# A change to a kernel

A Trainium2 kernel in raw Bass. Each change is traced through the code before it is run; then its result is given, and at the end why.

## The inputs

From the reference program:

~~~python
kernel_name = 'mk_conv_preact_d2_conv_nchw256_r4_b4fd0d'
~~~

The reference program's inputs, by name, type and shape:

~~~text
x: float32 [8, 64, 24, 24]
L0_conv_w_off: float32 [128, 64, 3, 3]
L0_conv_gamma: float32 [64]
L0_conv_beta: float32 [64]
L0_conv_w_pw: float32 [64, 64]
L1_conv_w1: float32 [8, 64]
L1_conv_b1: float32 [8]
L1_conv_w2: float32 [64, 8]
L1_conv_b2: float32 [64]
~~~

## The kernel

This version passes the check below. Parts that the changes do not touch are left out, as marked.

~~~python
import concourse.bass as bass
from concourse import mybir
from contextlib import ExitStack
def deform_conv_then_covariance_attention(nc, x, w_off, gamma, beta, w_pw, w1, b1, w2, b2, out):
    f32 = mybir.dt.float32
    i32 = mybir.dt.int32
    u32 = mybir.dt.uint32
    ALU = mybir.AluOpType
    ACT = mybir.ActivationFunctionType
    AXX = mybir.AxisListType.X
    MAX = bass.bass_isa.ReduceOp.max
    P = 128
    B, C, H, W = x.shape
    HID = w1.shape[0]
    T = B // 2
    PIX = H * W
    HH = H // 2
    Q = HH * W
    GR = W + 4
    GN = GR * GR
    GW = GR * (GR + 1)
    MR, MC = HH + 2, W + 2
# ... lines 23 to 31 stand in the diff
    TWO_BITS = 0x40000000
    STATS = 6
    x_pair = x.rearrange("(t par) c h w -> (par c) t (h w)", par=2)
    x_half = x.rearrange("b c (hh r) w -> hh c b (r w)", hh=2)
    out_half = out.rearrange("b c (hh r) w -> hh c b (r w)", hh=2)
    w_off_rows = w_off.rearrange("(c par) i kh kw -> par c (i kh kw)", par=2)
    ctx = ExitStack()
    with ctx:
        def sb(name, shape, dt=f32):
            return ctx.enter_context(nc.sbuf_tensor(name, shape, dt))
        def sem(name):
            return ctx.enter_context(nc.semaphore(name))
        xp_ = sb("x_pairs", [P, T, PIX])
        xh = sb("x_halves", [P, B, Q])
# ... lines 46 to 50 left out
        wpt = sb("w_pw_blocks", [P, P])
# ... lines 52 to 57 left out
        b2s = sb("b2_col", [P, 1])
        ident = sb("ident", [P, P])
# ... lines 60 to 69 stand in the diff
        eps = sb("eps", [P, 1])
        neg1 = sb("minus_one", [P, 1])
# ... lines 72 to 77 left out
        mv1 = sb("gn1_mean_var", [P, T, 2])
# ... lines 79 to 90 left out
        xd = sb("sampled", [P, B, Q])
# ... lines 92 to 118 left out
        mom = sb("bn_moments", [P, 2])
        g2 = sb("bn_channel", [P, 2])
# ... lines 121 to 135 stand in the diff
        S = sb("ns_s", [P, T, C])
        X = sb("ns_u_and_factor", [P, T, 1 + C])
        vv = sb("pooled", [P, 2, T])
        hd = sb("hidden", [HID, 2, T])
        att = sb("attention", [P, B])
        ar = sb("attention_rstd", [P, B])
        s1 = sb("out_scale", [P, B])
        c1 = sb("out_shift", [P, B])
        yo = sb("result", [P, B, Q])
        gmap_d = nc.dram_tensor("gmap_scratch", [B * C, GN], f32).ap()
        off_d = nc.dram_tensor("offset_scratch", [P * B * Q, 2], f32).ap()
        off_dv = off_d.rearrange("(p b q) k -> p b (q k)", p=P, b=B)
# ... lines 148 to 161 stand in the diff
        small_in = sem("small_inputs_in")
        wpn_zero = sem("w_pw_zeroed")
        pool_steps = sem("pool_steps")
        dve_steps = sem("dve_steps")
        act_steps = sem("act_steps")
# ... lines 167 to 171 left out
        wready = sem("weights_ready")
# ... lines 173 to 219 left out
        bn_mv = sem("bn_moments_ready")
        bn_ps = sem("bn_channel_in_psum")
# ... lines 222 to 244 stand in the diff
        q_ok = [sem(f"ns_factor_squared_ready_{k}") for k in range(2)]
        s_ps = sem("ns_next_s_in_psum")
# ... lines 247 to 253 left out
        out_scale_ok = sem("out_scale_ready")
# ... lines 255 to 257 left out
        class Steps:
            def __init__(self, eng, s, base=0, carrier=None):
                self.eng, self.s, self.base, self.n, self.carrier = eng, s, base, 0, carrier
            def then(self, ins):
                self.n = self.n + 1
                ins.then_inc(self.s, 1)
            def wait(self):
                self.eng.wait_ge(self.s, self.base + self.n)
                if self.carrier is not None:
                    self.eng.sem_inc(self.carrier, 1)
            def link(self, ins):
                self.then(ins)
                self.wait()
# ... lines 271 to 275 left out
        def windows(ap, n, step):
            return bass.AP(ap.tensor, ap.offset, [list(ap.ap[0]), [step, n]] + [list(d) for d in ap.ap[1:]])
        def a_level(g):
            t0, t1 = NS_HALF[g]
            return ps[:, Q_BANK[g], 0:(t1 - t0) * (1 + C)].rearrange("p (t c) -> p t c", c=1 + C)
        def b_level(g):
            t0, t1 = NS_HALF[g]
            return ps[:, S_BANK[g], 0:(t1 - t0) * (1 + C)].rearrange("p (t c) -> p t c", c=1 + C)
        def rows(ap):
            return ap.rearrange("p (r k) -> p r k", k=W)
# ... lines 286 to 291 stand in the diff
            sp.dma_start(xp_[:, 0, :], x_pair[:, 0, :]).then_inc(x_in[0], 16)
            sp.wait_ge(x_in[0], 16)
            for t in range(1, T):
                sp.dma_start(xp_[:, t, :], x_pair[:, t, :]).then_inc(x_in[t], 16)
            def copy_half_map(b):
                for hh in range(2):
# ... lines 298 to 317 left out
            for first, end in OUT_GROUPS:
# ... lines 319 to 321 left out
                for hh in range(2):
                    sp.dma_start(out_half[hh][:, first:end, :],
                                 yo[C * hh:C * hh + C, first:end, :]).then_inc(out_done, 16)
# ... lines 325 to 328 left out
        def _(pool):
            steps = Steps(pool, pool_steps)
            nc.gpsimd.memset(gmap[:, :, 0:2 * GR + 2], 0.0).then_inc(maps_zero, 1)
            nc.gpsimd.memset(gmap[:, :, (H + 1) * GR + 2:GW], 0.0).then_inc(maps_zero, 1)
            nc.gpsimd.memset(windows(gmap[:, :, 3 * GR - 2:3 * GR + 2], H - 1, GR), 0.0).then_inc(maps_zero, 1)
            whole = dict(allow_small_or_imprecise_dtypes=True)
            steps.link(nc.gpsimd.iota(iotaq[:], [[1, B * Q]], base=0, channel_multiplier=0, **whole))
            steps.link(nc.gpsimd.iota(iotag[:], [[1, W]], base=1, channel_multiplier=0, **whole))
            steps.link(nc.gpsimd.iota(f_row0[:], [[0, 1]], base=0, channel_multiplier=B * Q, **whole))
            steps.link(nc.gpsimd.iota(rowcol0[:, 1:2], [[0, 1]], base=1, channel_multiplier=0, **whole))
            for hh in range(2):
                half = slice(C * hh, C * hh + C)
# ... lines 341 to 346 stand in the diff
            for hh in range(2):
                half = slice(C * hh, C * hh + C)
                pool.dma_start(wpn[half, half], w_pw).then_inc(small_in, 16)
                pool.dma_start(w1n[:, hh, :], w1).then_inc(small_in, 16)
                pool.dma_start(w2n[half, :], w2).then_inc(small_in, 16)
                pool.dma_start(gb[half, 0:1], gamma.rearrange("(c k) -> c k", k=1)).then_inc(small_in, 16)
                pool.dma_start(gb[half, 1:2], beta.rearrange("(c k) -> c k", k=1)).then_inc(small_in, 16)
                pool.dma_start(b2s[half, :], b2.rearrange("(c k) -> c k", k=1)).then_inc(small_in, 16)
            pool.dma_start(b1s[:], b1.rearrange("(c k) -> c k", k=1)).then_inc(small_in, 16)
            pool.wait_ge(conv_ok, B - 1)
            for hh in range(2):
                pool.dma_start(xh[C * hh:C * hh + C], x_half[hh]).then_inc(xh_in, 16)
# ... lines 359 to 371 left out
            ch, at, q, row = (slp[:, j:j + 1] for j in range(4))
# ... lines 373 to 395 left out
        def _(act):
# ... lines 397 to 401 left out
            def normalised(b):
                t, src = b // 2, slice(C * (b % 2), C * (b % 2) + C)
# ... lines 404 to 443 left out
            nc.scalar.copy(wt[:, 3:6, :].rearrange("p a n -> p (a n)"), ps[:, 6, 0:3 * P]).then_inc(singles_ok, 1)
# ... lines 445 to 464 left out
            nc.scalar.activation(signs[:], excess[:], ACT.Sign, accum_out=counts[:, 0:1])
            act.wait_ge(wtrans, 3)
# ... lines 467 to 487 stand in the diff
            nc.scalar.activation(bnv[:, 0:1], bnv[:, 0:1], ACT.Sqrt, bias=eps[:], scale=-1.0).then_inc(bn_sd, 1)
            act.wait_ge(bn_ok, 1)
            for b in range(0, B, 2):
# ... lines 491 to 517 stand in the diff
            for k in range(ITERS - 1):
                act.wait_ge(q_ps, 2 * k + 2)
                nc.scalar.copy(X[:, T // 2:T], a_level(1)).then_inc(q_ok[1], 1)
                for g, (t0, t1) in enumerate(NS_HALF):
                    if k < ITERS - 2:
                        act.wait_ge(t_ok, 2 * k + g + 3)
# ... lines 524 to 529 stand in the diff
            act.wait_ge(att_ps, 1)
            nc.scalar.activation(att[:].rearrange("p (t par) -> p par t", par=2),
                                 pstat[:, 320:320 + B].rearrange("p (a n) -> p a n", a=2), ACT.Sigmoid,
                                 bias=b2s[:]).then_inc(att_ok, 1)
            act.wait_ge(out_scale_ok, 1)
            for b in range(OUT_SPLIT, B):
                nc.scalar.activation(yo[:, b, :], x1[:, b, :], ACT.Identity, bias=c1[:, b:b + 1],
                                     scale=s1[:, b:b + 1]).then_inc(yo_ok[1], 1)
        @block.tensor
        def _(pe):
            mm = nc.tensor.matmul
            def stay_busy(n, bank):
                for _ in range(n):
                    mm(ps[:, bank, 0:P], ident[:], ident[:], start=True, stop=True)
            def gn1_group(g, t0, t1):
# ... lines 545 to 547 left out
                mm(pstat[:, 2 * t0:2 * t0 + n], pairm[:], rhs, start=True, stop=True).then_inc(gn1_ps, 1)
# ... lines 549 to 559 left out
            for at, (first, second) in enumerate(((0, 3), (1, 4), (2, 5), (6, 6), (7, 7), (8, 8))):
                tap_to(lower, 5 + at // 3, at % 3, first)
                last = tap_to(upper, 5 + at // 3, at % 3, second)
                if at % 3 == 2:
                    last.then_inc(wtrans, 1)
            def conv(b, par, between=None):
# ... lines 566 to 571 left out
                def tile(par_out, chunk, rows, slot, first, start, stop):
                    out = slice(C * par_out, C * par_out + C)
                    at = first + 2 * GR * (NP * chunk + 1 - par_out)
# ... lines 575 to 583 left out
                for kx in range(3):
                    for par_out in range(2):
                        for chunk in range(2):
                            last = tile(par_out, chunk, slice(C * chunk, C * chunk + C), 3 + kx,
                                        (2 - chunk) * GR + kx + 2, start=False, stop=(kx == 2))
                last.then_inc(conv_ok, 1)
# ... lines 590 to 594 left out
            pe.wait_ge(small_in, 16 * 13)
# ... lines 596 to 603 stand in the diff
            last.then_inc(places_ps, 1)
            pe.wait_ge(wready, 1)
            pe.wait_ge(counts_ok, 1)
# ... lines 607 to 677 stand in the diff
                    for par in range(2):
                        h = slice(C * par, C * par + C)
# ... lines 680 to 692 stand in the diff
                    if k == 1:
                        pe.wait_ge(u_ok, g + 1)
                    products(g, a_level(g), factor, with_u).then_inc(q_ps, 1)
                for g in range(2):
                    pe.wait_ge(q_ok[g], k + 1)
                    if k:
                        pe.wait_ge(s_ok, 2 * k + g - 1)
# ... lines 700 to 706 stand in the diff
                    last = mm(pstat[h, 216 + t:217 + t], factor[h, t], X[h, t, 0:1], start=True, stop=True)
            last.then_inc(vec_ps, 1)
            pe.wait_ge(vec_ok, 1)
            mm(pstat[0:HID, 256:256 + B], w1t[:], vv[:].rearrange("p a n -> p (a n)"), start=True,
# ... lines 711 to 715 left out
        def _(dve):
            v = nc.vector
            steps = Steps(dve, dve_steps)
            link, then, wait = steps.link, steps.then, steps.wait
            v.memset(ones[:], 1.0).then_inc(ones_ok, 1)
            for j in range(32):
                last = v.memset(lane[:, j:j + 1], float(j))
# ... lines 723 to 725 left out
            wait()
            link(v.transpose(lanet[:], lane[:]))
            for q in range(0, P, 32):
                blk = slice(q, q + 32)
                last = v.tensor_tensor(ident[blk, blk], lane[blk], lanet[blk], ALU.is_equal)
            last.then_inc(consts, 1)
# ... lines 732 to 737 left out
            def over(m, k):
                g = m[:].rearrange("p (g k) -> p g k", k=k)
# ... lines 740 to 756 stand in the diff
                    for k in range(2):
                        then(v.bn_stats(st1[:, t, k, :], xp_[:, t, Q * k:Q * k + Q]))
                wait()
                for t in range(t0, t1):
                    last = v.bn_aggr(mv1[:, t, :], st1[:, t].rearrange("p a n -> p (a n)"))
                last.then_inc(gn1_mv, 1)
            def gn1_scale(g, t0, t1):
# ... lines 764 to 768 left out
                v.scalar_tensor_tensor(v1[:, t0:t1], view[:, :, 1], 0.5, dev, ALU.mult, ALU.add).then_inc(gn1_v, 1)
# ... lines 770 to 777 left out
            v.tensor_scalar(interior(0, C, 1, 2), xp_[0:C, 0, :].rearrange("p (r k) -> p r k", k=W), r1[0:C, 0:1],
                            nb1[0:C, 0:1], ALU.mult, ALU.add).then_inc(first_shift_ok, 1)
            dve.wait_ge(wtrans, 1)
            v.tensor_copy(wt[:, 0:3, :].rearrange("p a n -> p (a n)"), ps[:, 5, 0:3 * P]).then_inc(pairs_ok, 1)
            later_constants()
            gn1_mean_var(1, T)
            def differences(b, par):
                dve.wait_ge(half_map_in[b], 32)
                v.tensor_tensor(dx[:, par], hmap[:, b, :, 1:MC], hmap[:, b, :, 0:MC - 1],
                                ALU.subtract).then_inc(dx_ok, 1)
            def image_step(b, par, ahead=True, current=True, before=True, between=None):
# ... lines 789 to 812 left out
                if current:
# ... lines 814 to 820 left out
                    v.tensor_tensor(h[:, 0:2], h[:, 0:2], windows(off[:, b, :, 1], 2, 0), ALU.mult).then_inc(along, 1)
                if before:
                    dve.wait_ge(across, 2 * b)
                    v.tensor_tensor(xd[:, b - 1], vd[:], g[:, 1], ALU.add).then_inc(image_done, 1)
                if current:
                    dve.wait_ge(along, 4 * b + 2)
                    v.tensor_tensor(rows(h[:, 1]), rows(h[:, 1]), hmap[:, b, 1:1 + HH, 1:1 + W],
                                    ALU.add).then_inc(along, 1)
                    dve.wait_ge(chosen, 2 * b + 2)
                    v.tensor_tensor(h[:, 0], h[:, 0], mrow[:, par], ALU.add).then_inc(along, 1)
# ... lines 831 to 835 left out
            def locate_slot():
# ... lines 837 to 845 left out
                then(v.tensor_scalar(chans, chans, float(C * (B - 1)), None, ALU.min))
                link(v.tensor_scalar(place, place, float(Q - 1), None, ALU.min))
                v.scalar_tensor_tensor(gidx[:, 1:2], in_seven, chans, chan[:], ALU.max, ALU.add).then_inc(rows_ok, 1)
                then(v.tensor_scalar(at_seven, code, float(B * Q - 1), None, ALU.min))
                link(v.scalar_tensor_tensor(at_first, chans, float(Q) / C, place, ALU.mult, ALU.add))
# ... lines 851 to 859 stand in the diff
            image_step(B - 1, 1, ahead=False, between=locate_slot)
# ... lines 861 to 868 left out
            at, row, col, img, rr = (sl[:, j:j + 1] for j in range(5))
            def find_slot(steps):
                link, then = steps.link, steps.then
# ... lines 872 to 876 left out
                v.scalar_tensor_tensor(gidx[:, 1:2], img, float(C), chan[:], ALU.mult, ALU.add).then_inc(rows_ok, 1)
# ... lines 878 to 881 left out
            def sample_slot(n, steps):
# ... lines 883 to 886 left out
                for k in range(2):
                    last = v.tensor_scalar(tent[:, k, :], iotag[:], slr[:, k:k + 1], None, ALU.subtract)
# ... lines 889 to 894 left out
                link(v.tensor_tensor(inner, inner, tent[:, 1:2, :].broadcast_to([P, H, W]), ALU.mult))
                link(v.reduce_sum(slrow[:], inner, AXX))
                link(v.scalar_tensor_tensor(spare[:, 0:W], slrow[:], 1.0, tent[:, 0, :], ALU.mult, ALU.mult,
# ... lines 898 to 903 stand in the diff
                first = Steps(dve, after_steps)
# ... lines 905 to 909 left out
                v.reduce_sum(count[:], yof, AXX).then_inc(count_ok, 1)
# ... lines 911 to 931 left out
            link, then, wait = late.link, late.then, late.wait
# ... lines 933 to 941 left out
            v.tensor_tensor(mom[:, 0:1], mom[:, 0:1], slval[:], ALU.add)
            v.scalar_tensor_tensor(mom[:, 1:2], slval[:], slval[:], mom[:, 1:2], ALU.mult, ALU.add).then_inc(bn_mv, 1)
            def put_slot(b0, b1):
                v.copy_predicated(xd[:, b0:b1].rearrange("p b q -> p (b q)"),
                                  mask[:, b0:b1].rearrange("p b q -> p (b q)").bitcast(i32),
# ... lines 947 to 953 stand in the diff
            dve.wait_ge(bn_sd, 1)
            link(v.reciprocal(bnv[:, 1:2], bnv[:, 0:1]))
            link(v.tensor_tensor(bnv[:, 1:2], bnv[:, 1:2], gb[:, 0:1], ALU.mult))
# ... lines 957 to 1027 stand in the diff
                v.tensor_copy(X[:, t0:t1], a_level(0)).then_inc(q_ok[0], 1)
                for g, (t0, t1) in enumerate(NS_HALF):
                    dve.wait_ge(s_ps, 2 * k + g + 1)
                    v.scalar_tensor_tensor(X[:, t0:t1, 1:1 + C], b_level(g)[:, :, 1:1 + C], -0.5,
                                           windows(id15[:], t1 - t0, 0), ALU.mult, ALU.add).then_inc(t_ok, 1)
                    if k == 0:
                        v.tensor_copy(X[:, t0:t1, 0], b_level(g)[:, :, 0]).then_inc(u_ok, 1)
            dve.wait_ge(vec_ps, 1)
            dve.wait_ge(sn_ok, 1)
            for par in range(2):
                h = slice(C * par, C * par + C)
# ... lines 1039 to 1049 stand in the diff
                                ALU.add).then_inc(yo_ok[0], 1)
_INS = ['x', 'L0_conv_w_off', 'L0_conv_gamma', 'L0_conv_beta', 'L0_conv_w_pw',
# ... lines 1052 to 1070 left out
~~~

## The check

Each version is built for the chip and then run in the instruction-level simulator with its race detector on. The run must end, and the outputs must be finite and agree with the reference within bounds. A version can fail by a data race, a semaphore race, a deadlock, NaN or inf, wrong values, a read of memory that it has not written, or a refusal by the build. The simulator fills memory that was never written with NaN and refuses most reads of bytes that still belong to an earlier tile.

## Change 1, to the kernel above

~~~diff
--- before.py
+++ after.py
@@ -23,9 +23,9 @@
     NP = HH // 2
     BANK = 512
     TP = Q // 3
+    CHUNKS = 3 * B
     MAGIC = 1.5 * 2.0 ** 23
     ITERS = 5
-    G2 = B // 2
     OUT_GROUPS = ((0, 3), (3, B))
     OUT_SPLIT = 5
     EPS = 1e-5
@@ -60,10 +60,9 @@
         lane = sb("lane", [P, 32])
         lanet = sb("lane_of_partition", [P, 32])
         pairm = sb("sum_of_group_pair", [P, P])
-        halfm = sb("mean_of_halves", [P, P])
-        halfd = sb("deviation_from_halves", [P, P])
-        quadm = sb("mean_of_group_halves", [P, P])
-        quadd = sb("deviation_from_group_halves", [P, P])
+        halfs = sb("sum_of_halves", [P, P])
+        blockones = sb("ones_per_image", [P, P])
+        wst = sb("w_pw_stacked", [P, C])
         ones = sb("ones", [P, P])
         id64 = sb("ident_per_image", [P, C])
         id15 = sb("ident_times_1_5", [P, C])
@@ -121,15 +120,21 @@
         bnv = sb("bn_scalars", [P, 4])
         xr = sb("relu_out", [P, B, Q])
         x1 = sb("x1", [P, B, Q])
-        st3 = sb("gn2_stats", [P, B, 6])
-        mv3 = sb("gn2_mean_var", [P, B, 2])
-        g3 = sb("gn2_group", [P, 3, B, 2])
-        q3 = sb("gn2_second_moment", [P, B])
-        r3 = sb("gn2_rstd", [P, B])
-        nc3 = sb("gn2_center", [P, B])
-        xn = sb("centered", [P, B, Q])
-        xt = sb("centered_t", [TP, T, 3, 2, 2, C])
-        dg = sb("second_moment_share", [P, B])
+        xmean = sb("minus_x_mean", [P, B])
+        xt = sb("x1_t", [TP, CHUNKS, P])
+        rsum = sb("relu_sums", [P, B])
+        srn = sb("sum_rows", [B, C])
+        sapart = sb("sum_rows_apart", [B, B, C])
+        mc = sb("x1_mean", [P, T])
+        dev2 = sb("mean_deviation_squared", [P, T])
+        dprod = sb("diagonal_products", [P, T, C])
+        dsum = sb("second_moments", [P, T])
+        q3 = sb("gn2_moment", [P, T])
+        v3 = sb("gn2_var", [P, T])
+        sd3 = sb("gn2_std", [P, T])
+        rhs3 = sb("rstd_diagonals_and_shares", [P, T * C + T])
+        vals = sb("rstd_and_mean_offset", [P, 2, T])
+        nat = sb("rstd_and_mean_offset_per_half", [P, 2, B])
         tr = sb("trace", [P, T])
         rtr = sb("one_over_trace", [P, T])
         snorm = sb("sqrt_norm", [P, T])
@@ -148,14 +153,15 @@
         ps = ctx.enter_context(nc.psum_tensor("ps", [P, 8, BANK], f32))
         pstat = ps[:, 4, :]
         NS_HALF = ((0, T // 2), (T // 2, T))
-        Q_BANK, S_BANK = (0, 3), (1, 2)
-        X1_BANK = (0, 1, 2, 3, 5, 6, 7, 0)
-        X1_ACT = (0, 4, 5, 6)
-        COV_BANK = (7, 3)
-        pcov = [ps[:, bank, 0:T // 2 * P].rearrange("p (t c) -> p t c", c=P) for bank in COV_BANK]
+        Q_BANK, S_BANK = (2, 3), (6, 7)
+        XT_BANK = (0, 1, 2, 3, 5, 6)
+        XT_ACT = (1, 3, 5)
+        NAT_GROUPS = ((0, 5), (5, 10), (10, 15), (15, 18), (18, 21), (21, 24))
+        NAT_BANK = (5, 0, 1, 5, 0, 1)
+        pcov = ps[:, 7, 0:T * C].rearrange("p (t c) -> p t c", c=C)
+        prow = ps[:, 3, 0:T * C].rearrange("p (t c) -> p t c", c=C)
+        ptrace = ps[:, 3, T * C:T * C + T]
         places = pstat[:, 224:224 + Q]
-        var3 = pstat[:, 128:128 + B]
-        stat3 = pstat[:, 64:64 + 6 * B].rearrange("p (m b k) -> p m b k", m=3, b=B)
         x_in = [sem(f"x_tile_in_{t}") for t in range(T)]
         xh_in = sem("x_halves_in")
         w_in = sem("w_off_in")
@@ -222,23 +228,31 @@
         bn_v = sem("bn_var_ready")
         bn_sd = sem("bn_std_ready")
         bn_ok = sem("bn_scale_ready")
+        halfs_ok = sem("sum_of_halves_ready")
+        mean_ps = sem("x_mean_in_psum")
+        xc_ok = sem("x_centered")
         xr_ok = sem("relu_out_ready")
-        pw_ok = sem("pointwise_in_psum")
-        x1_stats_ok = sem("x1_statistics_taken")
-        x1_early = sem("x1_copied_by_act")
-        x1_late = sem("x1_copied_by_dve")
-        gn2_mv = sem("gn2_mean_var_ready")
-        gn2_ps = sem("gn2_group_in_psum")
-        gn2_q = sem("gn2_second_moment_ready")
+        wst_ok = sem("w_pw_stacked_ready")
+        pw_ok = sem("x1_t_in_psum")
+        xt_act = sem("x1_t_copied_by_act")
+        xt_dve = sem("x1_t_copied_by_dve")
+        rs_ok = sem("relu_sums_ready")
+        sums_ps = sem("x1_sums_in_psum")
+        apart_ok = sem("sum_rows_apart_ready")
+        mc_ok = sem("x1_mean_ready")
+        gm_ps = sem("group_mean_in_psum")
+        dev_ok = sem("mean_deviation_ready")
+        cov_ps = sem("cov_in_psum")
+        gn2_q = sem("gn2_moment_ready")
         gn2_vps = sem("gn2_var_in_psum")
         gn2_sd = sem("gn2_std_ready")
-        xn_ok = sem("centered_ready")
-        xt_ps = sem("centered_t_in_psum")
-        xt_ok = sem("centered_t_ready")
-        cov_ps = sem("cov_in_psum")
-        dg_ok = sem("second_moment_shares_ready")
+        rhs3_ok = sem("rstd_diagonals_ready")
+        row_ps = sem("rstd_rows_in_psum")
         rtr_ok = sem("traces_ready")
-        tr_ps = sem("trace_in_psum")
+        nat_ps = sem("x1_in_psum")
+        nat_ok = sem("x1_ready")
+        vals_ps = sem("rstd_per_half_in_psum")
+        vals_ok = sem("rstd_per_half_ready")
         sn_ok = sem("sqrt_norm_ready")
         t_ok = sem("ns_factor_ready")
         q_ps = sem("ns_factor_squared_in_psum")
@@ -286,6 +300,11 @@
         def rows3(ap):
             return ap.rearrange("p d (r k) -> p d r k", k=W)
         chans, place, in_seven, at_seven, at_first, code = (found[:, j:j + 1] for j in range(6))
+        xhf, xrf, x1f = (ap[:].rearrange("p b q -> p (b q)") for ap in (xh, xr, x1))
+        def x_chunk(n):
+            return ps[0:TP, XT_BANK[n // 4], P * (n % 4):P * (n % 4) + P]
+        def xt_group(g):
+            return xt[:, 4 * g:4 * g + 4, :].rearrange("p n c -> p (n c)"), ps[0:TP, XT_BANK[g], 0:4 * P]
         block = ctx.enter_context(nc.Block())
         @block.sync
         def _(sp):
@@ -341,6 +360,9 @@
                 steps.link(nc.gpsimd.iota(chan[half], [[0, 1]], base=0, channel_multiplier=1, **whole))
                 steps.link(nc.gpsimd.iota(rowcol0[half, 0:1], [[0, 1]], base=1 + HH * hh, channel_multiplier=0,
                                           **whole))
+            steps.link(nc.gpsimd.memset(blockones[:], 0.0))
+            for par in range(2):
+                steps.link(nc.gpsimd.memset(blockones[C * par:C * par + C, C * par:C * par + C], 1.0))
             steps.link(nc.gpsimd.iota(weight64[:], [[C, B]], base=0, channel_multiplier=0, **whole))
             pool.sem_inc(positions_ok, 1)
             pool.wait_ge(wpn_zero, 1)
@@ -467,21 +489,33 @@
             nc.scalar.copy(wpt[:], ps[:, 7, 0:P])
             nc.scalar.copy(w1t[:], ps[:, 7, P:P + HID])
             nc.scalar.copy(w2t[:], ps[0:HID, 7, 2 * P:3 * P]).then_inc(wready, 1)
+            act.wait_ge(mean_ps, 2)
+            nc.scalar.activation(xmean[:].rearrange("p (t par) -> p par t", par=2),
+                                 ps[:, 5, 0:B].rearrange("p (par t) -> p par t", par=2), ACT.Identity,
+                                 scale=-1.0).then_inc(act_steps, 1)
+            act.wait_ge(act_steps, 1)
+            act.wait_ge(xh_in, 32)
+            def center_x(b):
+                nc.scalar.activation(xh[:, b], xh[:, b], ACT.Identity, bias=xmean[:, b:b + 1]).then_inc(xc_ok, 1)
+            for b in range(4):
+                center_x(b)
             act.wait_ge(places_ps, 1)
             act.wait_ge(rows_ok, 1)
             nc.scalar.activation(xr[:, 0], places, ACT.Sign, accum_out=counts[:, 1:2])
             nc.scalar.activation(xr[:, 1], mask[:, B - 1], ACT.Sign, accum_out=counts[:, 2:3]).then_inc(counts_ok, 1)
             def sum_of_squares(g, b0, b1):
                 act.wait_ge(zeroed, g + 1)
-                nc.scalar.activation(xn[:, b0:b1], xd[:, b0:b1], ACT.Square,
+                nc.scalar.activation(x1[:, b0:b1], xd[:, b0:b1], ACT.Square,
                                      accum_out=sums[:, g, 1:2]).then_inc(sums_ok, 1)
             sum_of_squares(0, 0, STATS)
+            for b in range(4, B):
+                center_x(b)
             act.wait_ge(positions_ok, 1)
             act.wait_ge(slot_rc_ok, 1)
             for k in range(2):
                 last = nc.scalar.activation(stent[:, k], iotag[:], ACT.Abs, bias=slrc[:, k:k + 1], scale=-1.0)
             last.then_inc(act_steps, 1)
-            act.wait_ge(act_steps, 1)
+            act.wait_ge(act_steps, 2)
             nc.scalar.activation(stent[:], stent[:], ACT.Relu, bias=1.0, scale=-1.0).then_inc(tents_ok, 1)
             sum_of_squares(1, STATS, B)
             act.wait_ge(bn_v, 1)
@@ -491,27 +525,17 @@
                 act.wait_ge(slot_put, b // 2 + 2)
                 nc.scalar.activation(xr[:, b:b + 2, :], xd[:, b:b + 2, :], ACT.Relu, bias=bnv[:, 3:4],
                                      scale=bnv[:, 1:2]).then_inc(xr_ok, 1)
-            def copy_x1(b):
-                act.wait_ge(x1_stats_ok, b + 1)
-                nc.scalar.copy(x1[:, b], ps[:, X1_BANK[b], 0:Q]).then_inc(x1_early, 1)
-            def gn2_std(g):
-                half = slice(G2 * g, G2 * g + G2)
-                act.wait_ge(gn2_vps, g + 1)
-                nc.scalar.activation(q3[:, half], var3[:, half], ACT.Sqrt, bias=eps[:]).then_inc(gn2_sd, 1)
-            def copy_transposed(b):
-                act.wait_ge(xt_ps, b + 1)
-                nc.scalar.copy(xt[:, b // 2, :, :, b % 2, :].rearrange("p a h c -> p (a h) c"),
-                               ps[0:TP, 5 + b % 2, 0:3 * P].rearrange("p (a c) -> p a c", c=C)).then_inc(xt_ok, 1)
-            for b in X1_ACT[:2]:
-                copy_x1(b)
-            gn2_std(0)
-            for b in X1_ACT[2:]:
-                copy_x1(b)
-            for b in range(G2):
-                copy_transposed(b)
-            gn2_std(1)
-            for b in range(G2, B):
-                copy_transposed(b)
+            for g in XT_ACT:
+                act.wait_ge(pw_ok, g + 1)
+                nc.scalar.copy(*xt_group(g)).then_inc(xt_act, 1)
+            def copy_natural(j):
+                n0, n1 = NAT_GROUPS[j]
+                act.wait_ge(nat_ps, j + 1)
+                nc.scalar.copy(x1f[:, TP * n0:TP * n1], ps[:, NAT_BANK[j], 0:TP * (n1 - n0)]).then_inc(nat_ok, 1)
+            act.wait_ge(gn2_vps, 1)
+            nc.scalar.activation(sd3[:], pstat[:, 48:48 + T], ACT.Sqrt, bias=eps[:], scale=0.5).then_inc(gn2_sd, 1)
+            for j in range(3):
+                copy_natural(j)
             act.wait_ge(rtr_ok, 1)
             nc.scalar.activation(snorm[:], tr[:], ACT.Sqrt, scale=1.0 / PIX).then_inc(sn_ok, 1)
             nc.scalar.preload_act_table(ACT.Sigmoid)
@@ -524,6 +548,13 @@
                         if k == 0:
                             act.wait_ge(u_ok, g + 1)
                         nc.scalar.copy(S[:, t0:t1], b_level(g)[:, :, 1:1 + C]).then_inc(s_ok, 1)
+                if k < 3:
+                    copy_natural(3 + k)
+                if k == 2:
+                    act.wait_ge(vals_ps, 2)
+                    nc.scalar.copy(nat[:].rearrange("p k (t par) -> p par k t", par=2),
+                                   pstat[:, 128:128 + 2 * B].rearrange("p (par k t) -> p par k t", par=2,
+                                                                       k=2)).then_inc(vals_ok, 1)
             act.wait_ge(hid_ps, 1)
             nc.scalar.activation(hd[:], pstat[0:HID, 256:256 + B].rearrange("p (a n) -> p a n", a=2), ACT.Relu,
                                  bias=b1s[:]).then_inc(hid_ok, 1)
@@ -596,8 +627,22 @@
             nc.tensor.transpose(ps[:, 7, 0:P], wpn[:], ident[:])
             nc.tensor.transpose(ps[:, 7, P:P + HID], w1n[:].rearrange("p a n -> p (a n)"), ident[0:HID, 0:HID])
             nc.tensor.transpose(ps[0:HID, 7, 2 * P:3 * P], w2n[:], ident[:]).then_inc(wtrans, 1)
-            def start_x1(b):
-                mm(ps[:, X1_BANK[b], 0:Q], ident[:], xh[:, b, :], start=True, stop=False)
+            pe.wait_ge(halfs_ok, 1)
+            for par in range(2):
+                h = slice(C * par, C * par + C)
+                if par:
+                    pe.wait_ge(mean_ps, par)
+                mm(ps[:, 5, T * par:T * par + T], halfs[h, :], mv1[h, :, 0], start=True,
+                   stop=True).then_inc(mean_ps, 1)
+            def start_chunk(n):
+                pe.wait_ge(xc_ok, n // 3 + 1)
+                mm(x_chunk(n), xhf[:, TP * n:TP * n + TP], ident[:], start=(n % 4 == 0), stop=False)
+            def finish_group(g):
+                for n in range(4 * g, 4 * g + 4):
+                    pe.wait_ge(xr_ok, n // 6 + 1)
+                    last = mm(x_chunk(n), xrf[:, TP * n:TP * n + TP], wpt[:], start=False, stop=(n % 4 == 3))
+                last.then_inc(pw_ok, 1)
+            pe.wait_ge(mean_ps, 2)
             for b in range(B - 1):
                 pe.wait_ge(mask_ok, b + 1)
                 last = mm(places, ident[:], mask[:, b, :], start=(b == 0), stop=(b == B - 2))
@@ -607,71 +652,65 @@
             for k in range(3):
                 last = mm(ps[0:1, 7, 0:P], counts[:, k:k + 1], ident[:], start=(k == 0), stop=(k == 2))
             last.then_inc(counts_ps, 1)
-            pe.wait_ge(xh_in, 32)
             pe.wait_ge(off_ok, B)
-            for b in range(B - 2):
-                start_x1(b)
+            for n in range(12):
+                start_chunk(n)
             pe.wait_ge(most_ok, 1)
             pe.wait_ge(slot_off_in, 16)
-            stay_busy(10, 7)
+            for n in range(12, CHUNKS):
+                start_chunk(n)
             pe.wait_ge(bn_mv, 1)
-            mm(pstat[:, 32:34], halfm[:], mom[:], start=True, stop=True).then_inc(bn_ps, 1)
-            stay_busy(10, 7)
-            start_x1(B - 2)
-            def pointwise(b):
-                pe.wait_ge(xr_ok, b // 2 + 1)
-                mm(ps[:, X1_BANK[b], 0:Q], wpt[:], xr[:, b, :], start=False, stop=True).then_inc(pw_ok, 1)
-            def gn2_group(g):
-                pe.wait_ge(gn2_mv, g + 1)
-                rhs = mv3[:, G2 * g:G2 * g + G2, :].rearrange("p b k -> p (b k)")
-                for k, mat in enumerate((quadm, quadd, halfm)):
-                    at = 64 + 2 * B * k + 2 * G2 * g
-                    last = mm(pstat[:, at:at + 2 * G2], mat[:], rhs, start=True, stop=True)
-                last.then_inc(gn2_ps, 1)
-            def gn2_var(g):
-                pe.wait_ge(gn2_q, g + 1)
-                half = slice(G2 * g, G2 * g + G2)
-                mm(var3[:, half], quadm[:], q3[:, half], start=True, stop=True).then_inc(gn2_vps, 1)
-            def transposes(b):
-                pe.wait_ge(xn_ok, b + 1)
-                if b >= 2:
-                    pe.wait_ge(xt_ok, b - 1)
-                else:
-                    pe.wait_ge(x1_early, X1_ACT.index(X1_BANK.index(5 + b)) + 1)
-                for k in range(3):
-                    last = nc.tensor.transpose(ps[0:TP, 5 + b % 2, P * k:P * k + P],
-                                               xn[:, b, TP * k:TP * k + TP], ident[:])
-                last.then_inc(xt_ps, 1)
+            mm(pstat[:, 32:34], halfs[:], mom[:], start=True, stop=True).then_inc(bn_ps, 1)
+            stay_busy(6, 7)
             def covariance(t):
-                pe.wait_ge(xt_ok, 2 * t + 2)
-                if t == T // 2:
-                    pe.wait_ge(x1_late, X1_BANK.index(COV_BANK[1]))
-                if t == 0:
-                    pe.wait_ge(x1_early, X1_ACT.index(X1_BANK.index(7)) + 1)
+                group = (6 * t + 5) // 4
+                pe.wait_ge(xt_act, sum(g <= group for g in XT_ACT))
+                pe.wait_ge(xt_dve, sum(g <= group for g in range(len(XT_BANK)) if g not in XT_ACT))
                 for k in range(3):
                     for hh in range(2):
-                        m = xt[:, t, k, hh].rearrange("p a c -> p (a c)")
-                        last = mm(pcov[t // (T // 2)][:, t % (T // 2)], m, m, start=(k == 0 and hh == 0), stop=(k == 2 and hh == 1))
-                last.then_inc(cov_ps, 1)
-            for b in range(G2 + 2):
-                pointwise(b)
-            gn2_group(0)
-            pointwise(B - 2)
-            gn2_var(0)
-            pe.wait_ge(x1_early, 1)
-            start_x1(B - 1)
-            pointwise(B - 1)
-            pe.wait_ge(x1_early, 2)
-            stay_busy(5, 5)
-            pe.wait_ge(gn2_sd, 1)
-            gn2_group(1)
-            for b in range(G2):
-                transposes(b)
-            pe.wait_ge(x1_early, len(X1_ACT))
-            stay_busy(2, 7)
-            gn2_var(1)
+                        for par in range(2):
+                            m = xt[:, 6 * t + 3 * par + k, C * hh:C * hh + C]
+                            mm(pcov[C * par:C * par + C, t], m, m, start=(t == 0 and k == 0 and hh == 0), stop=False)
+            def remove_means(t):
+                pe.wait_ge(apart_ok, 1)
+                for par in range(2):
+                    last = mm(pcov[C * par:C * par + C, t], sapart[:, 2 * t + par], srn[:], start=False, stop=(t == T - 1))
+                return last
+            def natural(j):
+                if j >= 3:
+                    pe.wait_ge(nat_ok, j - 2)
+                n0, n1 = NAT_GROUPS[j]
+                for n in range(n0, n1):
+                    last = nc.tensor.transpose(ps[:, NAT_BANK[j], TP * (n - n0):TP * (n - n0) + TP], xt[:, n],
+                                               ident[0:TP, 0:TP])
+                last.then_inc(nat_ps, 1)
+            for g in range(3):
+                finish_group(g)
             covariance(0)
+            finish_group(3)
+            finish_group(4)
             covariance(1)
+            finish_group(5)
+            covariance(2)
+            pe.wait_ge(wst_ok, 1)
+            pe.wait_ge(rs_ok, T)
+            mm(pstat[0:B, 64:64 + C], rsum[:], wst[:], start=True, stop=True)
+            for par in range(2):
+                last = mm(pstat[C * par:C * par + C, 52:52 + T], wst[:], rsum[:, par:B:2], start=True, stop=True)
+            last.then_inc(sums_ps, 1)
+            covariance(3)
+            pe.wait_ge(mc_ok, 1)
+            mm(pstat[:, 56:56 + T], pairm[:], mc[:], start=True, stop=True).then_inc(gm_ps, 1)
+            for t in range(T):
+                last = remove_means(t)
+            last.then_inc(cov_ps, 1)
+            natural(0)
+            pe.wait_ge(gn2_q, 1)
+            mm(pstat[:, 48:48 + T], pairm[:], q3[:], start=True, stop=True).then_inc(gn2_vps, 1)
+            natural(1)
+            pe.wait_ge(rhs3_ok, 1)
+            mm(ps[:, 3, 0:T * C + T], blockones[:], rhs3[:], start=True, stop=True).then_inc(row_ps, 1)
+            natural(2)
             def products(g, out, left, right):
                 t0, t1 = NS_HALF[g]
                 for t in range(t0, t1):
@@ -680,13 +719,6 @@
                         last = mm(out[h, t - t0], left[h, t], right[h, t], start=True, stop=True)
                 return last
             factor, square, with_u = X[:, :, 1:1 + C], X[:, :, 1:1 + C], X[:]
-            for b in range(G2, B):
-                transposes(b)
-            pe.wait_ge(dg_ok, 1)
-            mm(pstat[:, 192:192 + B], ones[:], dg[:], start=True, stop=True).then_inc(tr_ps, 1)
-            covariance(T - 2)
-            covariance(T - 1)
-            pe.wait_ge(x1_late, G2)
             for k in range(ITERS - 1):
                 for g in range(2):
                     pe.wait_ge(t_ok, 2 * k + g + 1)
@@ -700,7 +732,16 @@
                         products(g, b_level(g)[:, :, 1:1 + C], S, square).then_inc(s_ps, 1)
                     else:
                         products(g, b_level(g), S, with_u).then_inc(s_ps, 1)
+                if k < 3:
+                    natural(3 + k)
+                if k < 2:
+                    h = slice(C * k, C * k + C)
+                    if k:
+                        pe.wait_ge(vals_ps, k)
+                    mm(pstat[:, 128 + B * k:128 + B * k + B], halfs[h, :], vals[h].rearrange("p k t -> p (k t)"),
+                       start=True, stop=True).then_inc(vals_ps, 1)
             pe.wait_ge(t_ok, 2 * ITERS)
+            pe.wait_ge(vals_ok, 1)
             for t in range(T):
                 for par in range(2):
                     h = slice(C * par, C * par + C)
@@ -740,17 +781,15 @@
                 return [g[:, :, j:j + 1].broadcast_to([P, P // k, k]) for j in range(k)]
             dve.wait_ge(consts, 1)
             v.tensor_tensor(pairm[:].rearrange("p (g k) -> p g k", k=2), *over(ident, 2), ALU.add).then_inc(mats, 1)
-            def late_constants():
+            def sum_of_halves():
                 idh = ident[:].rearrange("p (h c) -> p h c", h=2)
                 h0, h1 = (idh[:, j:j + 1, :].broadcast_to([P, 2, C]) for j in range(2))
-                then(v.tensor_tensor(halfm[:].rearrange("p (h c) -> p h c", h=2), h0, h1, ALU.add))
+                v.tensor_tensor(halfs[:].rearrange("p (h c) -> p h c", h=2), h0, h1, ALU.add).then_inc(halfs_ok, 1)
+            def late_constants():
                 link(v.tensor_tensor(id64[:], ident[:, 0:C], ident[:, C:P], ALU.add))
-                link(v.tensor_tensor(quadm[:].rearrange("p (g k) -> p g k", k=2), *over(halfm, 2), ALU.add))
-                then(v.tensor_scalar(halfm[:], halfm[:], 0.5, None, ALU.mult))
                 then(v.tensor_scalar(id15[:], id64[:], 1.5, None, ALU.mult))
-                link(v.tensor_scalar(quadm[:], quadm[:], 0.25, None, ALU.mult))
-                v.tensor_tensor(halfd[:], ident[:], halfm[:], ALU.subtract)
-                then(v.tensor_tensor(quadd[:], ident[:], quadm[:], ALU.subtract))
+                dve.wait_ge(wready, 1)
+                v.tensor_tensor(wst[:], wpt[:, 0:C], wpt[:, C:P], ALU.add).then_inc(wst_ok, 1)
             def gn1_mean_var(t0, t1):
                 for t in range(t0, t1):
                     dve.wait_ge(x_in[t], 16)
@@ -851,9 +890,9 @@
                 v.scalar_tensor_tensor(gidx[:, 0:1], at_seven, at_first, f_row0[:], ALU.max, ALU.add).then_inc(rows_ok, 1)
                 zero_far(0, 0, STATS)
             differences(0, 0)
+            sum_of_halves()
             gn1_scale(2, 1, T)
             differences(1, 1)
-            late_constants()
             image_step(0, 0, ahead=False, before=False)
             for b in range(1, B - 1):
                 image_step(b, b % 2)
@@ -898,6 +937,7 @@
                                             accum_out=slval[:]))
             dve.wait_ge(counts_ps, 1)
             v.reduce_max(most[:], ps[0:1, 7, 0:P], AXX).then_inc(most_ok, 1)
+            late_constants()
             dve.wait_ge(most_ok, 1)
             more = v.value_load(most[0:1, :].bitcast(i32))
             with v.If(more > TWO_BITS):
@@ -947,7 +987,7 @@
                                   slval[:].broadcast_to([P, (b1 - b0) * Q])).then_inc(slot_put, 1)
             put_slot(0, 1)
             dve.wait_ge(bn_ps, 1)
-            link(v.tensor_scalar(g2[:], pstat[:, 32:34], -1.0 / (B * Q), None, ALU.mult))
+            link(v.tensor_scalar(g2[:], pstat[:, 32:34], -0.5 / (B * Q), None, ALU.mult))
             v.scalar_tensor_tensor(bnv[:, 0:1], g2[:, 0:1], g2[:, 0:1], g2[:, 1:2], ALU.mult,
                                    ALU.add).then_inc(bn_v, 1)
             put_slot(1, 2)
@@ -957,71 +997,52 @@
             v.scalar_tensor_tensor(bnv[:, 3:4], g2[:, 0:1], bnv[:, 1:2], gb[:, 1:2], ALU.mult, ALU.add).then_inc(bn_ok, 1)
             for b in range(2, B, 2):
                 put_slot(b, b + 2)
-            def x1_stats(b):
-                dve.wait_ge(pw_ok, b + 1)
-                v.bn_stats(st3[:, b, :], ps[:, X1_BANK[b], 0:Q]).then_inc(x1_stats_ok, 1)
-            def gn2_mean_var(g):
-                dve.wait_ge(x1_stats_ok, G2 * g + G2)
-                for b in range(G2 * g, G2 * g + G2):
-                    last = v.bn_aggr(mv3[:, b], st3[:, b])
-                last.then_inc(gn2_mv, 1)
-            def gn2_second(g):
-                half = slice(G2 * g, G2 * g + G2)
-                dve.wait_ge(gn2_ps, g + 1)
-                link(v.tensor_copy(g3[:, :, half, :], stat3[:, :, half, :]))
-                link(v.tensor_tensor(q3[:, half], g3[:, 1, half, 0], g3[:, 1, half, 0], ALU.mult))
-                v.tensor_tensor(q3[:, half], q3[:, half], mv3[:, half, 1], ALU.add).then_inc(gn2_q, 1)
-            def center(g):
-                half = slice(G2 * g, G2 * g + G2)
-                dve.wait_ge(gn2_sd, g + 1)
-                link(v.reciprocal(r3[:, half], q3[:, half]))
-                link(v.scalar_tensor_tensor(nc3[:, half], g3[:, 2, half, 0], -1.0, r3[:, half], ALU.mult, ALU.mult))
-                for b in range(G2 * g, G2 * g + G2):
-                    if b in X1_ACT:
-                        dve.wait_ge(x1_early, X1_ACT.index(b) + 1)
-                        src = x1[:, b]
-                    else:
-                        src = ps[:, X1_BANK[b], 0:Q]
-                    v.tensor_scalar(xn[:, b], src, r3[:, b:b + 1], nc3[:, b:b + 1], ALU.mult,
-                                    ALU.add).then_inc(xn_ok, 1)
-            def copy_x1(b):
-                v.tensor_copy(x1[:, b], ps[:, X1_BANK[b], 0:Q]).then_inc(x1_late, 1)
-            for b in range(G2):
-                x1_stats(b)
-            gn2_mean_var(0)
-            x1_stats(G2)
-            gn2_second(0)
-            x1_stats(G2 + 1)
-            x1_stats(G2 + 2)
-            x1_stats(G2 + 3)
-            gn2_mean_var(1)
-            center(0)
-            gn2_second(1)
-            for b in range(1, G2):
-                copy_x1(b)
-            center(1)
-            copy_x1(B - 1)
-            link(v.tensor_tensor(dg[:], mv3[:, :, 0], g3[:, 2, :, 0], ALU.subtract))
-            link(v.tensor_tensor(dg[:], dg[:], dg[:], ALU.mult))
-            link(v.tensor_tensor(dg[:], dg[:], mv3[:, :, 1], ALU.add))
-            link(v.tensor_tensor(dg[:], dg[:], r3[:], ALU.mult))
-            v.tensor_tensor(dg[:], dg[:], r3[:], ALU.mult).then_inc(dg_ok, 1)
-            dve.wait_ge(tr_ps, 1)
-            for par in range(2):
-                h = slice(C * par, C * par + C)
-                trace = pstat[h, 192:192 + B].rearrange("p (t a) -> p a t", a=2)[:, par]
-                link(v.tensor_scalar(tr[h], trace, float(Q), None, ALU.mult))
-            v.reciprocal(rtr[:], tr[:]).then_inc(rtr_ok, 1)
-            dve.wait_ge(rtr_ok, 1)
-            for g, (t0, t1) in enumerate(NS_HALF):
-                dve.wait_ge(cov_ps, t1)
-                for par in range(2):
-                    h = slice(C * par, C * par + C)
-                    last = v.tensor_tensor(S[h, t0:t1], pcov[g][h, :, h],
-                                           rtr[h, t0:t1].unsqueeze(2).broadcast_to([C, t1 - t0, C]), ALU.mult)
-                link(last)
+            def copy_group(g):
+                dve.wait_ge(pw_ok, g + 1)
+                v.tensor_copy(*xt_group(g)).then_inc(xt_dve, 1)
+            def relu_sums(j):
+                dve.wait_ge(xr_ok, j + 1)
+                v.reduce_sum(rsum[:, 2 * j:2 * j + 2], xr[:, 2 * j:2 * j + 2], AXX).then_inc(rs_ok, 1)
+            copy_group(0)
+            relu_sums(0)
+            relu_sums(1)
+            copy_group(2)
+            relu_sums(2)
+            copy_group(4)
+            relu_sums(3)
+            dve.wait_ge(sums_ps, 1)
+            srow = pstat[0:B, 64:64 + C]
+            v.tensor_scalar(srn[:], srow, -1.0 / PIX, None, ALU.mult)
+            v.tensor_tensor(sapart[:], windows(srow, B, 0), ident[0:B, 0:B].unsqueeze(2).broadcast_to([B, B, C]),
+                            ALU.mult).then_inc(apart_ok, 1)
+            link(v.scalar_tensor_tensor(mc[:], pstat[:, 52:52 + T], 1.0 / PIX, mv1[:, :, 0], ALU.mult, ALU.add))
+            dve.sem_inc(mc_ok, 1)
+            dve.wait_ge(gm_ps, 1)
+            gm2 = pstat[:, 56:56 + T]
+            then(v.scalar_tensor_tensor(vals[:, 1], gm2, -0.5, mv1[:, :, 0], ALU.mult, ALU.add))
+            link(v.scalar_tensor_tensor(mc[:], gm2, -0.5, mc[:], ALU.mult, ALU.add))
+            then(v.tensor_tensor(dev2[:], mc[:], mc[:], ALU.mult))
+            dve.wait_ge(cov_ps, 1)
+            link(v.tensor_tensor(dprod[:], pcov, windows(id64[:], T, 0), ALU.mult))
+            link(v.reduce_sum(dsum[:], dprod[:], AXX))
+            v.scalar_tensor_tensor(q3[:], dsum[:], 1.0 / PIX, dev2[:], ALU.mult, ALU.add).then_inc(gn2_q, 1)
+            dve.wait_ge(gn2_vps, 1)
+            dve.wait_ge(gn2_sd, 1)
+            link(v.reciprocal(vals[:, 0], sd3[:]))
+            then(v.tensor_tensor(rhs3[:, 0:T * C].rearrange("p (t c) -> p t c", c=C), windows(id64[:], T, 0),
+                                 vals[:, 0].unsqueeze(2).broadcast_to([P, T, C]), ALU.mult))
+            link(v.tensor_tensor(v3[:], vals[:, 0], vals[:, 0], ALU.mult))
+            v.tensor_tensor(rhs3[:, T * C:T * C + T], dsum[:], v3[:], ALU.mult).then_inc(rhs3_ok, 1)
+            then(v.tensor_tensor(dprod[:], pcov, vals[:, 0].unsqueeze(2).broadcast_to([P, T, C]), ALU.mult))
+            dve.wait_ge(row_ps, 1)
+            link(v.reciprocal(rtr[:], ptrace))
+            for t0, t1 in NS_HALF:
+                for t in range(t0, t1):
+                    then(v.scalar_tensor_tensor(S[:, t], dprod[:, t], rtr[:, t:t + 1], prow[:, t], ALU.mult, ALU.mult))
+                wait()
                 v.scalar_tensor_tensor(X[:, t0:t1, 1:1 + C], S[:, t0:t1], -0.5, windows(id15[:], t1 - t0, 0), ALU.mult,
                                        ALU.add).then_inc(t_ok, 1)
+            v.tensor_copy(tr[:], ptrace).then_inc(rtr_ok, 1)
             for k in range(ITERS - 1):
                 t0, t1 = NS_HALF[0]
                 dve.wait_ge(q_ps, 2 * k + 1)
@@ -1039,11 +1060,14 @@
                 last = v.scalar_tensor_tensor(vv[h, par, :], pstat[h, 216:216 + T], 1.0 / C, snorm[h], ALU.mult,
                                               ALU.mult)
             last.then_inc(vec_ok, 1)
-            dve.wait_ge(x1_early, len(X1_ACT))
+            dve.wait_ge(nat_ok, len(NAT_GROUPS))
+            dve.wait_ge(vals_ok, 1)
             dve.wait_ge(att_ok, 1)
-            link(v.tensor_tensor(ar[:], att[:], r3[:], ALU.mult))
+            link(v.tensor_tensor(ar[:], att[:], nat[:, 0], ALU.mult))
+            then(v.tensor_tensor(c1[:], ar[:], nat[:, 1], ALU.mult))
             v.tensor_scalar(s1[:], ar[:], 1.0, None, ALU.add)
-            v.scalar_tensor_tensor(c1[:], g3[:, 0, :, 0], -1.0, ar[:], ALU.mult, ALU.mult).then_inc(out_scale_ok, 1)
+            wait()
+            v.tensor_tensor(c1[:], c1[:], xmean[:], ALU.subtract).then_inc(out_scale_ok, 1)
             dve.wait_ge(out_scale_ok, 1)
             for b in range(OUT_SPLIT):
                 v.tensor_scalar(yo[:, b], x1[:, b], s1[:, b:b + 1], c1[:, b:b + 1], ALU.mult,
~~~

### Trace

1. Hunks in order.
- Constants: `CHUNKS = 3 * B`; `G2` goes.
- SBUF: `halfm/halfd/quadm/quadd`, `xn` and the gn2 tiles go; `halfs`, `blockones`, `wst`, `xmean`, `xt` [TP,24,P], `sapart`, `dprod`, `rhs3`, `vals`, `nat` arrive.
- PSUM map: Q_BANK (2,3), S_BANK (6,7), XT_BANK (0,1,2,3,5,6), NAT_BANK (5,0,1,5,0,1), `pcov` bank 7, `prow` and `ptrace` bank 3.
- Semaphores replaced; helpers `x_chunk`, `xt_group`.
- Pool: three memsets of `blockones`.
- ACT: `xmean`, in-place `center_x`, scratch `xn`→`x1`, `act_steps` 1→2, copies of x1_t, std, natural copies, `nat`.
- PE: mean matmuls, chunks, covariance, `remove_means`, `natural`, rows in bank 3, `vals` matmuls.
- DVE: `sum_of_halves`, moved `late_constants`, scale -0.5, new statistics and NS start, `tr` copy, final scale.

2. Sizes. Eight entries in the old `X1_BANK` fit B=8, T=4. `places` starts at 224 in a 512-column bank, so Q≤288; Q=288 gives TP=96 with three chunks per image. A natural group is at most 5·96=480 columns. SBUF gives back `xn` (9216 bytes) and 2048 bytes of matrices, more than `sapart` 2048, `dprod` 1024, `rhs3` 1040, the two new matrices 1024 and `wst` 256 take. Space closes.

3. Mean. `halfs[h, :]` against `mv1[h, :, 0]` puts image 2t+par in column T·par+t. The two matmuls use different row tiles in bank 5; `pe.wait_ge(mean_ps, par)` separates them. ACT reads after `mean_ps` 2. The next PE write of bank 5 is chunk 16, which waits `xc_ok` 6, after the ACT read. `act_steps` is 1 after `xmean` and 2 after the tents, matching the two waits. Who last read bank 5 before the mean matmul lies partly in left-out conv lines; nothing is concluded from them.

4. Chunks. `start=(n % 4 == 0)` clears the bank's bits over the 96 partitions (Trainium skill, PSUM page: `first_mm` clears bits of the bank by quadrant, and a write onto a clear bit overwrites). Chunks 1, 2, 3 overwrite on first contact, and `finish_group` then adds. Chunk 0 waits `xc_ok` 1; 11 waits 4; 12 waits 5; 23 waits 8. Does ACT reach center 4 to 7 without PE? It needs `zeroed` 1 from DVE's `locate_slot`, so there is no cycle. `xr_ok`: chunk 0→1, 12→3, 23→4. Sound.

5. Covariance waits. Group index for t=0..3 is 1,2,4,5; `xt_act` waits 1,1,2,3 and `xt_dve` waits 1,2,3,3. DVE copies 0,2,4 on `pw_ok` 1,3,5; ACT copies 1,3,5 on 2,4,6. PE runs groups 0–2, cov 0, 3–4, cov 1, 5, cov 2: every wait is met by an earlier group. The first write of each column tile of bank 7 has start=True at t=0; other t regions find clear bits. `stay_busy(6, 7)` comes before it, and DVE's read of counts in bank 7 precedes `bn_mv`.

6. Means. `srn` is -s/PIX and `sapart` is s on its own row, so K=8 matmuls subtract s sᵀ/PIX. `windows(srow, B, 0)` is the only PSUM input of its instruction. Bank 4: sums, then `mc_ok` before the gm matmul, `gn2_q` before the variance matmul; ACT's std read precedes `rhs3_ok`. The `vals` matmuls are separated by `vals_ps`, and `vals_ok` precedes the 216 columns. Closed.

7. Constants. `late_constants` now runs just after `most_ok`, before `link` is rebound to `late`. It waits `wready` before reading `wpt`. Is `blockones` ordered before PE reads it? Pool links the memsets, then raises `positions_ok`; ACT waits that before the tents, whose result passes through `tents_ok` to the statistics. The chain appears to reach PE, though DVE's tents wait is left out.

8. Arithmetic. `halfs` is twice the old `halfm`, matched by -0.5. Variance is 0.5 times the pair sum of dsum/PIX + dev². Result: s1·(x-centred x1) + ar·(m−g) + m, which is `c1 - xmean` with `xmean` = -m. Values agree.

9. Natural. natural(0) writes bank 5 after `xt_dve` 3, (1) bank 0, (2) bank 1, all evacuated. natural(3..5) wait `nat_ok` 1..3. ACT copies 3+k after its k-th S work; PE issues them after k's products. No cycle.

10. Bank 3. PE writes `ps[:, 3, 0:T * C + T]`, 260 columns; group 3's ACT copy was waited for in covariance(3). DVE reads `ptrace` in the reciprocal and `prow[:, t]` in the S products. First half: after `wait()`, X raises `t_ok` to 1. PE's k=0, g=0 writes `a_level(0)` in bank 2 while DVE reads `prow` for the second half from bank 3. Different banks, closed.

11. Second half: S for t=2,3, `wait()`, X raises `t_ok` to 2. Next on DVE is `v.tensor_copy(tr[:], ptrace).then_inc(rtr_ok, 1)`, which still reads bank 3, columns 256:260, all 128 partitions. PE at k=0, g=1 does `pe.wait_ge(t_ok, 2 * k + g + 1)`, value 2, then `products(g, a_level(g), factor, with_u)`. `a_level(1)` is `Q_BANK[1]` = 3, columns 0:130.

Is there an order between them? PE's other wait there is `u_ok`, only for k == 1. `rtr_ok` is awaited by ACT alone, and ACT gates PE only later through `q_ok`. `t_ok` 2 comes from the instruction before the copy, so it does not cover it.

Does disjointness of columns help? The Trainium skill's PSUM page says TensorE writing and VectorE reading one bank × quadrant at once is a collision even at disjoint columns, and that ordering must be by bank. All four quadrants are shared here. The timing is also tight: PE has only four 64-wide products of g=0 to finish before it sits on `t_ok` 2, and the same event lets DVE move on to the copy.

12. Does the kernel rely on bank-level order elsewhere? ACT waits `u_ok` before reading `b_level(g)` because DVE reads the same bank, a read against a read. The bank is treated there as the unit of conflict.

13. Remaining places. `b_level(1)` is bank 7, where DVE read `pcov`; `dprod` completed before `t_ok` 2. `nat` and `snorm` have their waits. No deadlock appears. The single firm fault is the late `ptrace` read in bank 3 against PE's `a_level(1)` write: nothing orders the two, and both are released at the same moment. The forecast is a PSUM bank conflict at the start of the NS iterations, before any output is compared.

Verdict before the run: it fails with a data race (chance of passing: 13 in 100).

### Result

The version failed with a data race.

~~~text
PsumBankConflict: PSUM bank conflict (core 0): PE WRITE(ps) and the earlier DVE READ(ps) both use PSUM bank 3, partitions 0-31, and nothing orders them: the earlier instruction is DVE instruction #219 and engine PE is only synchronized with DVE instructions through #218.
Prior Instruction I-1560 : DVE TensorCopy out=[dt.float32@trace_set:[[4, 128], [1, 4]]] in=[dt.float32@ps_set+1792:[[4096, 128], [1, 4]]]  update:S[traces_ready]++1
Current Instruction I-925 :  PE Matmult wait:S[ns_factor_ready]>=2 out=[dt.float32@ps_set+1536:[[4096, 64], [1, 65]]] in=[dt.float32@ns_u_and_factor_set+130:[[260, 64], [1, 65]], dt.float32@ns_u_and_factor_set+131:[[260, 64], [1, 64]]] start_tensor_calc=True stop_tensor_calc=True tile_size=(64, 64) tile_position=(0, 0) 
~~~

## Trying a fix

Step 11 found this fault. DVE instruction #219, I-1560, is the `tr` copy reading bank 3 at columns 256 to 259; #218 is the X write raising `t_ok` to 2. PE's I-925, waiting `ns_factor_ready` >= 2, writes `a_level(1)` there, at column 0. The copy must precede that increment.

~~~diff
--- before.py
+++ after.py
@@ -1037,4 +1037,5 @@
             dve.wait_ge(row_ps, 1)
             link(v.reciprocal(rtr[:], ptrace))
+            v.tensor_copy(tr[:], ptrace).then_inc(rtr_ok, 1)
             for t0, t1 in NS_HALF:
                 for t in range(t0, t1):
@@ -1043,5 +1044,4 @@
                 v.scalar_tensor_tensor(X[:, t0:t1, 1:1 + C], S[:, t0:t1], -0.5, windows(id15[:], t1 - t0, 0), ALU.mult,
                                        ALU.add).then_inc(t_ok, 1)
-            v.tensor_copy(tr[:], ptrace).then_inc(rtr_ok, 1)
             for k in range(ITERS - 1):
                 t0, t1 = NS_HALF[0]
~~~

With the copy beside the reciprocal, every DVE read of bank 3 precedes the second `t_ok` increment, which PE awaits before writing `a_level(1)`. `rtr_ok` still rises once, `steps` counts are unchanged, and `row_ps` already covers the data. ACT only gets its trace earlier. The remaining risk is a fault in the iterations, natural copies or final scale, none of which the failing run need have reached; their printed waits and arithmetic appear sound. Chance of passing: 84 in 100.

The patched version passed the check.

The pass, in the simulator and not on a chip, confirms that moving the copy orders its read before the second `t_ok` increment. This cures the fault and adds no wait. It gives up only the copy's place behind the S products. "The copy must precede that increment" is too strict: with the copy left in place, a PE wait on `rtr_ok` before `a_level(1)` would order the two as well. The forecast's "none of which the failing run need have reached" is false for the iterations: group 0's four products precede I-925 on PE.

## Why change 1 failed

The deciding rule, from the Trainium skill's PSUM page, is order by bank × quadrant. Before the change the trace sat in bank 4, outside the iteration's banks, and `link(last)` completed the covariance reads of bank 3 before `t_ok`. A chip is exposed too: an overlap raises `PSUM_COLLISION` and can give wrong read data, here in the trace behind `snorm`. How often the two would overlap is not run.

The trace in hindsight. The forecast before the first run was right and by the true cause, decided in step 11. One detail there is false: "only four 64-wide products". The right operand is `with_u`, so each of the four streams 65 columns. The finding does not depend on it. Step 4 is incomplete: before centers 4 to 7 ACT also waits for PE's `places_ps`. PE raises that before its first chunk, so there is still no cycle. Step 7's order for `blockones` ran through a DVE wait that is left out, and step 3 left the earlier use of bank 5 open. The patched version keeps both and passes, which settles them for the simulator. The trace named no second fault, and none showed.

To carry over. When a PSUM bank is given a second use, list every access of its first use by another engine, small trailing copies included, and check that each is ordered before the next writer, for example because it stands on its engine before the compute instruction whose increment the writer waits for, or through a wait of its own; separate columns in one bank × quadrant do not help.
